# A change to a kernel

A Trainium2 kernel in Tile. Each change is traced through the code before it is run; then its result is given, and at the end why.

## The inputs

From the reference program:

~~~python
kernel_name = 'mk_adj_seq_d2_adj_512_4fa527'
~~~

The reference program's inputs, by name, type and shape:

~~~text
x: float32 [2708, 512]
adj: int32 [2708, 2708]
L0_gnn_Wq: float32 [512, 512]
L0_gnn_bq: float32 [512]
L0_gnn_Wk: float32 [512, 512]
L0_gnn_bk: float32 [512]
L0_gnn_Wv: float32 [512, 512]
L0_gnn_bv: float32 [512]
L0_gnn_Wo: float32 [512, 512]
L0_gnn_bo: float32 [512]
L0_gnn_W1: float32 [2048, 512]
L0_gnn_b1: float32 [2048]
L0_gnn_W2: float32 [512, 2048]
L0_gnn_b2: float32 [512]
L0_gnn_ln1_g: float32 [512]
L0_gnn_ln1_b: float32 [512]
L0_gnn_ln2_g: float32 [512]
L0_gnn_ln2_b: float32 [512]
L1_gnn_Wq: float32 [512, 512]
L1_gnn_bq: float32 [512]
L1_gnn_Wk: float32 [512, 512]
L1_gnn_bk: float32 [512]
L1_gnn_Wv: float32 [512, 512]
L1_gnn_bv: float32 [512]
L1_gnn_Wo: float32 [512, 512]
L1_gnn_bo: float32 [512]
L1_gnn_W1: float32 [2048, 512]
L1_gnn_b1: float32 [2048]
L1_gnn_W2: float32 [512, 2048]
L1_gnn_b2: float32 [512]
L1_gnn_ln1_g: float32 [512]
L1_gnn_ln1_b: float32 [512]
L1_gnn_ln2_g: float32 [512]
L1_gnn_ln2_b: float32 [512]
~~~

## The kernel

This version passes the check below. Parts that the changes do not touch are left out, as marked.

~~~python
from contextlib import ExitStack
import concourse.bass as bass
import concourse.tile as tile
from concourse import mybir
from concourse.masks import make_identity
from concourse._compat import with_exitstack
F32 = mybir.dt.float32
I32 = mybir.dt.int32
U16 = mybir.dt.uint16
BF16 = mybir.dt.bfloat16
AF = mybir.ActivationFunctionType
ALU = mybir.AluOpType
AX = mybir.AxisListType
PSUM = bass.MemoryType.PSUM
DRAM = bass.MemoryType.DRAM
P = 128
DM = 512
NH = 8
DK = DM // NH
FF = 2048
NC = DM // P
NP = NH // 2
NFC = FF // P
TB = 512
KB = 512
EPS = 1e-5
NEG = -1.0e9
LOWEST = -3.0e38
SAFE = 60.0
LIST = 24
SEG = 247
CAPS = (22, 14, 13, 12, 12, 11, 11, 10, 10, 9, 9, 9, 9, 8, 8, 8, 7, 7, 7, 6, 5, 3)
SLOTS = 2
QB = 3
LAG = 3
KVB = 5
CXB = 3
AHEAD = 8
XB, XBS = 256, 11
LEAD = 1.3
QT = 6
OWN = 9
EARLY = 3
PACE = (0.62, 0.72)
@with_exitstack
def by_rows(ctx: ExitStack, tc: tile.TileContext, x, xT, adj, layers, out):
    nc = tc.nc
    N = x.shape[0]
    NT = (N + P - 1) // P
    NKB = (N + KB - 1) // KB
    blocks = [(b, min(TB, N - b)) for b in range(0, N, TB)]
    const = ctx.enter_context(tc.tile_pool(name="const", bufs=1))
    big = ctx.enter_context(tc.tile_pool(name="big", bufs=1))
    dram = ctx.enter_context(tc.tile_pool(name="dram", bufs=1, space=DRAM))
    ident = const.tile([P, P], F32, name="ident")
    make_identity(nc, ident)
    mhalf = const.tile([P, 1], F32, name="mhalf")
    nc.gpsimd.memset(mhalf, -0.5)
    qT_d = dram.tile([DM, N], F32, name="qT_d")
    cT_d = dram.tile([DM, N], F32, name="cT_d")
    x1_d = dram.tile([N, DM], F32, name="x1_d")
    x1T_d = dram.tile([DM, N], F32, name="x1T_d")
    def chunked(ap):
        return ap.rearrange("(c p) n -> p c n", p=P)
    def spread(pool, vec, name):
        t = pool.tile([P, DM], F32, name=name)
        nc.sync.dma_start(out=t, in_=vec.to_broadcast([P, DM]))
        return t
    def project(w, srcT):
        kT = big.tile([P, NP, N], F32, tag="kT", name="kT")
        v = big.tile([P, NT, DM], F32, tag="v", name="v")
        with tc.tile_pool(name="pw", bufs=1) as pw, tc.tile_pool(
            name="px", bufs=3
        ) as px, tc.tile_pool(name="pp", bufs=4, space=PSUM) as pp:
            xs = {}
            def load(i):
                b, bw = blocks[i]
                xs[i] = px.tile([P, NC, TB], F32, tag="xg", name="xg")
                nc.sync.dma_start(out=xs[i][:, :, :bw], in_=chunked(srcT)[:, :, b : b + bw])
            load(0)
            wt = {}
            for n in ("Wk", "Wq", "Wv"):
                wt[n] = pw.tile([P, NC, DM], F32, tag=n, name=n)
                nc.sync.dma_start(out=wt[n], in_=chunked(w[n]))
            bk = pw.tile([P, NC], F32, name="bk")
            nc.sync.dma_start(out=bk, in_=w["bk"])
            bq = pw.tile([P, NC], F32, name="bq")
            nc.sync.dma_start(out=bq, in_=w["bq"])
            bv = spread(pw, w["bv"], "bv")
            for i, (b, bw) in enumerate(blocks):
# ... lines 91 to 93 left out
                for m in range(NC):
                    ps = pp.tile([P, TB], F32, tag="ps", name="ps")
# ... lines 96 to 106 left out
                qs = px.tile([P, NC, TB], F32, tag="qs", name="qs", bufs=2)
                for m in range(NC):
                    ps = pp.tile([P, TB], F32, tag="ps", name="ps")
# ... lines 110 to 121 left out
                for t0 in range(0, bw, P):
                    r = min(P, bw - t0)
                    ps = pp.tile([P, TB], F32, tag="ps", name="ps")
# ... lines 125 to 134 left out
    def attend(kT, v):
        with tc.tile_pool(name="aq", bufs=2) as aq, tc.tile_pool(
            name="am", bufs=2
        ) as am, tc.tile_pool(name="asc", bufs=4) as asc, tc.tile_pool(
            name="apt", bufs=6
        ) as apt, tc.tile_pool(name="asm", bufs=4) as asm, tc.tile_pool(
            name="ps_s", bufs=2, space=PSUM
        ) as ps_s, tc.tile_pool(name="ps_t", bufs=2, space=PSUM) as ps_t, tc.tile_pool(
            name="ps_c", bufs=2, space=PSUM
        ) as ps_c:
            ready = {}
            def prepare(t):
                q0, r = t * P, min(P, N - t * P)
                qt = aq.tile([P, NP, P], F32, tag="qt", name="qt")
                nc.sync.dma_start(out=qt[:, :, :r], in_=chunked(qT_d)[:, :, q0 : q0 + r])
                aj = am.tile([P, N], I32, tag="aj", name="aj", bufs=1)
                nc.sync.dma_start(out=aj[:r], in_=adj[q0 : q0 + r, :])
                mk = am.tile([P, N], F32, tag="mk", name="mk")
                nc.vector.tensor_scalar(mk[:r], aj[:r], 0.0, NEG, ALU.is_equal, ALU.mult)
                dg = asm.tile([P, P], F32, tag="dg", name="dg", bufs=1)
# ... lines 155 to 159 left out
            def scores(t, j):
                r = min(P, N - t * P)
                qt, mk = ready[t]
                s = [asc.tile([P, NT * P], F32, tag="s", name="s") for _ in range(2)]
                for a in range(2):
                    nc.gpsimd.memset(s[a][:, N:], 0.0)
                mx = asm.tile([P, 2, NKB], F32, tag="mx", name="mx")
                for c in range(NKB):
                    k0, kw = c * KB, min(KB, N - c * KB)
                    ps = ps_s.tile([P, 2, KB], F32, tag="ps", name="ps")
# ... lines 170 to 189 left out
                nm = asm.tile([P, 2], F32, tag="nm", name="nm")
                nc.vector.tensor_reduce(nm[:r], mx[:r], AX.X, ALU.max, negate=True)
                rs = asm.tile([P, 2], F32, tag="rs", name="rs")
# ... lines 193 to 200 left out
                ri = asm.tile([P, 2], F32, tag="ri", name="ri")
                nc.vector.reciprocal(ri[:r], rs[:r])
                rb = asm.tile([P, 2, DK], F32, tag="rb", name="rb")
                nc.vector.tensor_copy(rb[:r], ri[:r].unsqueeze(2).to_broadcast([r, 2, DK]))
                return s, rb
            def weigh(t, j, s, rb, ct):
                r = min(P, N - t * P)
                cp = ps_c.tile([P, P], F32, tag="cp", name="cp", bufs=1)
                rp = ps_c.tile([P, P], F32, tag="rp", name="rp", bufs=1)
                def flip(g):
                    pts = []
                    n = min(4, NT - g)
                    for a in range(2):
                        tp = ps_t.tile([P, 4, P], F32, tag="tp", name="tp")
# ... lines 215 to 220 left out
                        pt = apt.tile([P, 4, P], F32, tag="pt", name="pt")
                        if a == 0:
                            nc.vector.tensor_copy(pt[:, :n, :r], tp[:, :n, :r])
                        else:
                            nc.scalar.copy(pt[:, :n, :r], tp[:, :n, :r])
                        pts.append(pt)
# ... lines 227 to 254 left out
                rt = asm.tile([P, P], F32, tag="rt", name="rt", bufs=2)
                nc.scalar.copy(rt[:, :r], rp[:, :r])
                nc.vector.tensor_tensor(ct[:, j, :r], cp[:, :r], rt[:, :r], ALU.mult)
            def finish(t, j, s, rb, ct):
                weigh(t, j, s, rb, ct)
                if j == NP - 1:
                    q0, r = t * P, min(P, N - t * P)
                    nc.gpsimd.dma_start(out=chunked(cT_d)[:, :, q0 : q0 + r], in_=ct[:, :, :r])
            prepare(0)
            pending = None
            for t in range(NT):
                ct = aq.tile([P, NP, P], F32, tag="ct", name="ct")
# ... lines 267 to 274 left out
    def feed_forward(w, src, dst, dstT):
        w1 = big.tile([P, NC, FF], F32, tag="kT", name="w1")
        w2 = big.tile([P, NFC, DM], F32, tag="v", name="w2")
        with tc.tile_pool(name="fw", bufs=1) as fw, tc.tile_pool(
            name="fx", bufs=2
        ) as fx, tc.tile_pool(name="fh", bufs=NFC) as fh, tc.tile_pool(
            name="fs", bufs=4
        ) as fs, tc.tile_pool(name="ps_o", bufs=2, space=PSUM) as ps_o, tc.tile_pool(
            name="ps_t", bufs=2, space=PSUM
        ) as ps_t, tc.tile_pool(name="ps_f", bufs=3, space=PSUM) as ps_f:
            wo = fw.tile([P, NC, DM], F32, name="wo")
# ... lines 286 to 289 left out
            b1 = fw.tile([P, NFC], F32, name="b1")
            nc.sync.dma_start(out=b1, in_=w["b1"])
            inputs = {}
            def load(i):
                b, bw = blocks[i]
                cg = fx.tile([P, NC, TB], F32, tag="cg", name="cg")
                nc.sync.dma_start(out=cg[:, :, :bw], in_=chunked(cT_d)[:, :, b : b + bw])
                xs = []
                for t0 in range(0, bw, P):
                    r = min(P, bw - t0)
                    xt = fs.tile([P, DM], F32, tag="xt", name="xt", bufs=6)
                    nc.sync.dma_start(out=xt[:r], in_=src[b + t0 : b + t0 + r, :])
                    nc.gpsimd.tensor_tensor(xt[:r], xt[:r], bo[:r], ALU.add)
                    xs.append(xt)
                inputs[i] = (cg, xs)
# ... lines 305 to 314 left out
            def norm(z, r, gain, shift):
                st = fs.tile([P, 6], F32, tag="st", name="st")
                nc.vector.bn_stats(st[:r], z[:r])
                mv = fs.tile([P, 2], F32, tag="mv", name="mv")
                nc.vector.bn_aggr(mv[:r], st[:r])
                va = fs.tile([P, 1], F32, tag="va", name="va")
                nc.vector.tensor_scalar(va[:r], mv[:r, 1:2], EPS, None, ALU.add)
                rd = fs.tile([P, 1], F32, tag="rd", name="rd")
# ... lines 323 to 328 left out
            def flip(z, r, to, t0):
                tp = ps_t.tile([P, NC, P], F32, tag="tp", name="tp")
                for c in range(NC):
                    nc.tensor.transpose(tp[:, c, :r], z[:r, c * P : (c + 1) * P], ident[:r, :r])
                nc.scalar.copy(to[:, :, t0 : t0 + r], tp[:, :, :r])
            def after_attention(i):
# ... lines 335 to 337 left out
                for n, t0 in enumerate(range(0, bw, P)):
                    r = min(P, bw - t0)
                    ps = ps_o.tile([P, DM], F32, tag="po", name="po")
# ... lines 341 to 348 left out
                    h = fs.tile([P, DM], F32, tag="h", name="h", bufs=8)
# ... lines 350 to 353 left out
            def turn(i, hs):
                b, bw = blocks[i]
                hT = fx.tile([P, NC, TB], F32, tag="hT", name="hT")
                for n, t0 in enumerate(range(0, bw, P)):
                    r = min(P, bw - t0)
                    flip(hs[n], r, hT, t0)
                    nc.gpsimd.tensor_tensor(hs[n][:r], hs[n][:r], b2[:r], ALU.add)
                return hT
            def hidden(i, hT):
                b, bw = blocks[i]
                fts = []
                for f in range(NFC):
                    ps = ps_f.tile([P, TB], F32, tag="pf", name="pf")
# ... lines 367 to 374 left out
                    ft = fh.tile([P, TB], F32, tag="ft", name="ft")
# ... lines 376 to 378 left out
            def finish(i, hs, fts):
                b, bw = blocks[i]
                oT = None
                if dstT is not None:
                    oT = fx.tile([P, NC, TB], F32, tag="cg", name="oT")
                for n, t0 in enumerate(range(0, bw, P)):
                    r = min(P, bw - t0)
                    ps = ps_o.tile([P, DM], F32, tag="po", name="po")
# ... lines 387 to 394 left out
                    z = fs.tile([P, DM], F32, tag="z", name="z", bufs=3)
# ... lines 396 to 415 left out
    for n, w in enumerate(layers):
        last = n == len(layers) - 1
        kT, v = project(w, xT if n == 0 else x1T_d)
        attend(kT, v)
        feed_forward(w, x if n == 0 else x1_d, out if last else x1_d, None if last else x1T_d)
@with_exitstack
def by_edges(ctx: ExitStack, tc: tile.TileContext, x, xT, adj, layers, out, good):
    nc = tc.nc
    N = x.shape[0]
    NT = (N + P - 1) // P
    LW = N - (NT - 1) * P
    NL = len(layers)
# ... lines 428 to 434 left out
    const = ctx.enter_context(tc.tile_pool(name="const", bufs=1))
    dram = ctx.enter_context(tc.tile_pool(name="dram", bufs=1, space=DRAM))
    wts = ctx.enter_context(tc.tile_pool(name="wts", bufs=1))
    rows = ctx.enter_context(tc.tile_pool(name="rows", bufs=1))
    small = ctx.enter_context(tc.tile_pool(name="small", bufs=4))
    dn = ctx.enter_context(tc.tile_pool(name="dn", bufs=2))
    ps_a = ctx.enter_context(tc.tile_pool(name="ps_a", bufs=1, space=PSUM))
    ps_f = ctx.enter_context(tc.tile_pool(name="ps_f", bufs=3, space=PSUM))
    ps = ctx.enter_context(tc.tile_pool(name="ps", bufs=3, space=PSUM))
    own = {}
    at = None
    ident = const.tile([P, P], F32, name="ident")
    make_identity(nc, ident)
    ones = const.tile([P, P], F32, name="ones")
    nc.gpsimd.memset(ones, 1.0)
    mhalf = const.tile([P, 1], F32, name="mhalf")
    nc.gpsimd.memset(mhalf, -0.5)
    idx = const.tile([P, NT, LIST], I32, name="idx")
    minus = const.tile([P, NT, LIST], F32, name="minus")
    ident_i = const.tile([P, NT], I32, name="ident_i")
    flags = const.tile([P, 4 + NL], F32, name="flags")
    nc.vector.memset(flags, 1.0)
    kv_d = [dram.tile([N, 2 * DM], F32, name=f"kv_d{n}") for n in range(NL)]
    q_d = [dram.tile([N, DM], F32, name=f"q_d{n}") for n in range(NL)]
    q_own = dram.tile([N, DM], F32, name="q_own")
    zT_d = [None] + [dram.tile([NT, P, NC, P], F32, name=f"zT_d{n}") for n in range(1, NL)]
    xb_d = [None] + [dram.tile([N, DM], F32, name=f"xb_d{n}") for n in range(1, NL)]
    rec_d = dram.tile([N, 32], F32, name="rec_d")
    def chunked(ap):
        return ap.rearrange("(c p) n -> p c n", p=P)
    def matrix(w, name, tag, by=None):
        src = chunked(w[name])
        t = wts.tile([P, src.shape[1], src.shape[2]], F32, tag=tag, name=tag)
        if by:
            by.dma_start(out=t, in_=src)
            return t
        k = max(1, src.shape[1] // 4)
        for c in range(0, src.shape[1], k):
            nc.sync.dma_start(out=t[:, c : c + k, :], in_=src[:, c : c + k, :])
        return t
    def row(w, name, tag=None):
        t = rows.tile([P, DM], F32, tag=tag or name, name=name)
        nc.sync.dma_start(out=t, in_=w[name].to_broadcast([P, DM]))
        return t
    def given_column(w, name):
        t = small.tile([P, NC], F32, tag=name, name=name, bufs=1)
        nc.sync.dma_start(out=t, in_=w[name])
        return t
    def turned_row(col, name, scale):
        t = rows.tile([P, DM], F32, tag=name, name=name)
        dg = dn.tile([P, NC, P], F32, tag="row", name="dg", bufs=3)
        for c in range(NC):
            nc.vector.tensor_scalar(
                dg[:, c, :], ident, col[:, c : c + 1], scale, ALU.mult, ALU.mult
            )
        yield t
        pr = ps.tile([P, DM], F32, tag="g", name="pr")
        for c in range(NC):
            nc.tensor.matmul(pr[:, c * P : (c + 1) * P], ones, dg[:, c, :], start=True, stop=True)
        nc.vector.tensor_copy(t, pr)
    def project(xs, r, wm, name, other=False):
        o = (ps_f if other else ps).tile([P, DM], F32, tag="f" if other else "g", name=name)
        for c in range(NC):
            nc.tensor.matmul(o[:r], xs(c), wm[:, c, :], start=(c == 0), stop=(c == NC - 1))
        return o
    def finish(steps):
        for _ in steps:
            pass
    def column(w, name):
        t = small.tile([P, NC], F32, tag=name, name=name, bufs=1)
        nc.sync.dma_start(out=t, in_=w[name].rearrange("o (c p) -> p (o c)", p=P))
        return t
    def size(g):
        return min(P, N - g * P)
    def lists_of(pa):
        codes = [pa.tile([P, N], F32, tag=f"code{i}", name="code", bufs=1) for i in range(2)]
        def halves(code, kind, i):
            return code.bitcast(kind).rearrange("p (n two) -> p n two", two=2)[:, :, i]
# ... lines 513 to 520 left out
        diag = pa.tile([P, P], I32, tag="diag", name="diag", bufs=1)
        nc.gpsimd.tensor_copy(diag, ident)
        parts = [(m, min(SEG, N - m)) for m in range(0, N, SEG)]
        eighth = pa.tile([P, NT, len(parts)], F32, tag="eighth", name="eighth", bufs=1)
        nc.gpsimd.memset(eighth[:, NT - 1, :], 0.0)
        top = pa.tile([P, NT, LIST], F32, tag="top", name="top", bufs=1)
        nc.gpsimd.memset(top[:, NT - 1, :], 0.0)
        rec = pa.tile([P, NT, 32], F32, tag="rec", name="rec", bufs=1)
# ... lines 529 to 536 left out
        by = pa.tile([P, LIST], F32, tag="by", name="by", bufs=1)
# ... lines 538 to 544 left out
        tri = pa.tile([P, P], F32, tag="tri", name="tri", bufs=1)
# ... lines 546 to 554 left out
        new = pa.tile([P, NT, 32], F32, tag="new", name="new", bufs=1)
# ... lines 556 to 562 left out
        def kept():
            t, tops = full.pop(0)
            nc.gpsimd.tensor_copy(eighth[: size(t), t, :], tops[: size(t), :, 7])
        def lists(t):
            q0, r = t * P, size(t)
            aj = pa.tile([P, N], I32, tag="aj", name="aj")
# ... lines 569 to 576 left out
            tops = pa.tile([P, len(parts), 8], F32, tag="tops", name="tops", bufs=3)
# ... lines 578 to 581 left out
            for k in range(0, LIST, 8):
                nc.vector.max(out=top[:r, t, k : k + 8], in_=left[:r])
                if k + 8 < LIST:
                    cb = pa.tile([P, len(parts) * 8], F32, tag="cb", name="cb")
# ... lines 586 to 592 left out
        def counted():
            while full:
                kept()
            big = lambda name: pa.tile([P, NT, LIST], F32, tag=name, name=name, bufs=1)
# ... lines 597 to 599 left out
            count = pa.tile([P, NT], F32, tag="count", name="count", bufs=1)
# ... lines 601 to 617 left out
            a2 = pa.tile([P, 2, LIST], F32, tag="sum0", name="sum0", bufs=1)
# ... lines 619 to 625 left out
            a = pa.tile([P, LIST], F32, tag="sum1", name="sum1", bufs=1)
            nc.vector.tensor_tensor(a, a2[:, 0, :], a2[:, 1, :], ALU.add)
            run = pa.tile([P, LIST], F32, tag="run0", name="run0", bufs=1)
# ... lines 629 to 631 left out
            while step < LIST:
                nxt = pa.tile([P, LIST], F32, tag=f"run{k}", name=f"run{k}", bufs=1)
# ... lines 634 to 641 left out
            most = pa.tile([P, 1], F32, tag="most", name="most", bufs=1)
# ... lines 643 to 646 left out
        def ranked(hot, before, half):
            at = pa.tile([P, NT], F32, tag="at", name="at", bufs=1)
            for h in range(2):
                ts = slice(h * half, (h + 1) * half)
                pr = ps.tile([P, DM], F32, tag="g", name="pr")
# ... lines 652 to 673 left out
            ranks = pa.tile([P, NT], I32, tag="ranks", name="ranks", bufs=1)
# ... lines 675 to 694 left out
            for load in (back, rest):
                for move in moved:
                    tc.add_manual_dep(
# ... lines 698 to 705 left out
        def listed():
            nc.vector.tensor_scalar(idx, new[:, :, :LIST], 1.0, 1.0, ALU.max, ALU.subtract)
            nc.vector.tensor_scalar(minus, new[:, :, :LIST], 0.0, NEG, ALU.is_equal, ALU.mult)
        return lists, counted, ranked, listed
    def first(w, meanwhile):
        xg = []
        def load():
            i = len(xg)
            b = i % XBS * XB
            bw = min(XB, N - b)
            t = wts.tile([P, NC, XB], F32, tag=f"w1_{5 + i % 3}", name="xg")
            nc.sync.dma_start(out=t[:, :, :bw], in_=chunked(xT)[:, :, b : b + bw])
            xg.append(t)
        def tokens(t, again):
            i, c0 = t * P // XB, t * P % XB
            if c0 == 0 and len(xg) < 2 * XBS:
                load()
            xs = xg[i + again * XBS]
            return lambda c: xs[:, c, c0 : c0 + size(t)]
# ... lines 725 to 730 left out
        pa = tc.tile_pool(name="pa", bufs=2)
        lists, counted, ranked, listed = lists_of(pa.__enter__())
        done, before = 0, None
        for t in range(NT):
            r = size(t)
            xs = tokens(t, 0)
            kv = wts.tile([P, 2 * DM], F32, tag=f"w2_{5 + t % 3}", name="kvs")
# ... lines 738 to 763 left out
    def first_queries(bq, wq, listed, pa, tokens, meanwhile):
# ... lines 765 to 767 left out
        def written():
            t, qs = made.pop(0)
            if t + 2 < NT:
                out = q_d[0][t * P : (t + 2) * P, :].rearrange("(two p) c -> p two c", p=P)
                nc.sync.dma_start(out=out, in_=qs)
                return
            for i in range(2):
                r = size(t + i)
                nc.sync.dma_start(out=q_d[0][(t + i) * P : (t + i) * P + r, :], in_=qs[:r, i])
        for t in range(NT):
# ... lines 778 to 781 left out
            if t % 2 == 0:
                qs = wts.tile([P, 2, DM], F32, tag=f"w2_{5 + t // 2 % 3}", name="qs")
# ... lines 784 to 787 left out
            if t == OWN - 1:
                listed()
                pa.__exit__(None, None, None)
                at = ctx.enter_context(tc.tile_pool(name="at", bufs=2))
                for g in blocks[0]:
                    own[g] = at.tile([P, DM], F32, tag="q", name="q", bufs=QB)
                to = dict(own)
                next(ahead)
            if t in (OWN, OWN + 2):
                k = (t - OWN) // 2
                zTs = [turned_own(g, xr) for g, xr in zip(blocks[k], xrs)]
                for g, xr, zT in zip(blocks[k], xrs, zTs):
                    own_query(g, zT, to.get(g, xr), bq, wq)
                    advance(0.5)
                xrs = [own_rows(g) for g in blocks[1]] if k == 0 else []
            meanwhile(t)
        while made:
            written()
    def own_rows(g):
        r = size(g)
        xr = dn.tile([P, DM], F32, tag="row", name="xr", bufs=3)
        gather(xr[:r], x, ident_i[:r, g : g + 1])
        return xr
    def turned_own(g, xr):
        zT = dn.tile([P, NC, P], F32, tag="cT", name="zT", bufs=3)
        flip(xr, size(g), zT[:, :, : size(g)])
        return zT
    def own_query(g, zT, to, bq, wq):
        r = size(g)
        q = project(lambda c: zT[:, c, :r], r, wq, "q")
        nc.vector.scalar_tensor_tensor(to[:r], q[:r], DK**-0.5, bq[:r], ALU.mult, ALU.add)
        if g in blocks[1]:
            nc.sync.dma_start(out=q_own[g * P : g * P + r, :], in_=to[:r])
    def checked():
        sc = at.tile([P, LIST, NH], F32, tag="sc", name="checks", bufs=2)
        sc = sc.rearrange("p s h -> p (s h)")
        longer, most, least = sc[:, :NT], sc[:, NT : NT + 1], sc[:, NT + 1 : NT + 3]
        nc.vector.memset(least, 0.0)
        for g in range(NT):
            nc.gpsimd.tensor_copy(longer[:, g : g + 1], minus[:, g, CAPS[g] : CAPS[g] + 1])
        nc.vector.tensor_reduce(most, longer, AX.X, ALU.max)
        nc.vector.tensor_scalar(flags[:, 1:2], most, 0.0, None, ALU.is_lt)
        nc.vector.tensor_reduce(least[:, 0:1], minus[:, : NT - 1, 0], AX.X, ALU.min)
        nc.vector.tensor_copy(least[:LW, 1:2], minus[:LW, NT - 1, 0:1])
        nc.vector.tensor_scalar(flags[:, 2:4], least, 0.0, None, ALU.is_equal)
    def fetch(n, to, table, g):
        r = size(g)
        if n == 0:
            gather(to[:r], table, ident_i[:r, g : g + 1])
        else:
            nc.sync.dma_start(out=to[:r], in_=table[g * P : g * P + r, :])
    def gather(to, table, s):
        nc.gpsimd.indirect_dma_start(
            out=to,
            out_offset=None,
            in_=table[:, :],
            in_offset=bass.IndirectOffsetOnAxis(ap=s, axis=0),
            bounds_check=N - 1,
            oob_is_err=False,
        )
    def asked(n, g):
        r = size(g)
        if g in own:
            return own.pop(g)
        q = at.tile([P, DM], F32, tag="q", name="q", bufs=QB)
        if n == 0 and g not in blocks[1]:
            gather(q[:r], q_d[0], ident_i[:r, g : g + 1])
        else:
            table = q_own if n == 0 else q_d[n]
            nc.sync.dma_start(out=q[:r], in_=table[g * P : g * P + r, :])
        return q
    def chunks_of(g):
        S = CAPS[g]
        k = (S + SLOTS - 1) // SLOTS
        cuts = [-(-S * i // k) for i in range(k + 1)]
        return [(g, a, b - a) for a, b in zip(cuts, cuts[1:])]
    class Tile:
        def __init__(self, g, q):
            self.g, self.r, self.q = g, size(g), q
            self.sc = at.tile([P, LIST, NH], F32, tag="sc", name="sc", bufs=2)
            self.p = at.tile([P, LIST, NH], F32, tag="p", name="p", bufs=2)
            self.acc = None
# ... lines 870 to 883 left out
        def weigh(self, kv, s0, c):
            r, g, p = self.r, self.g, self.p
            if s0 == 0:
                self.acc = at.tile([P, SLOTS, DM], F32, tag="acc", name="acc", bufs=2)
                self.wide = c
            for s in range(s0, s0 + c):
                nc.scalar.activation(
                    p[:r, s, :], self.sc[:r, s, :], AF.Exp, bias=minus[:r, g, s : s + 1]
                )
            to = self.acc[:r] if s0 == 0 else kv[:r, :, DM:]
            for i in range(1, c):
                for h in range(NH):
# ... lines 896 to 912 left out
        def sums(self, peak):
# ... lines 914 to 927 left out
            su = small.tile([P, NH], F32, tag="su", name="su")
# ... lines 929 to 933 left out
        def divided(self):
            r = self.r
            cx = at.tile([P, DM], F32, tag="cx", name="cx", bufs=CXB)
            for h in range(NH):
                hd = slice(h * DK, (h + 1) * DK)
                nc.scalar.activation(
                    cx[:r, hd], self.acc[:r, 0, hd], AF.Copy, scale=self.su[:r, h : h + 1]
                )
            return cx
    def loads(n):
        ready = []
        for g, s0, c in (chunk for g in order for chunk in chunks_of(g)):
            r = size(g)
            kv = at.tile([P, SLOTS, 2 * DM], F32, tag="kv", name="kv", bufs=KVB)
            for s in range(s0, s0 + c):
                gather(kv[:r, s - s0, :], kv_d[n], idx[:r, g, s : s + 1])
            ready.append(kv)
            if len(ready) > EARLY:
                yield ready.pop(0)
        yield from ready
    def norm(z, r, gain, shift):
        st = small.tile([P, 6], F32, tag="st", name="st")
        nc.vector.bn_stats(st[:r], z[:r])
        mv = small.tile([P, 2], F32, tag="mv", name="mv")
        nc.vector.bn_aggr(mv[:r], st[:r])
        va = small.tile([P, 1], F32, tag="va", name="va")
        nc.vector.tensor_scalar(va[:r], mv[:r, 1:2], EPS, None, ALU.add)
        rd = small.tile([P, 1], F32, tag="rd", name="rd")
# ... lines 962 to 966 left out
    def flip(z, r, to, shift=None):
        tp = ps.tile([P, NC, P], F32, tag="g", name="tp")
        for c in range(NC):
            nc.tensor.transpose(tp[:, c, :r], z[:r, c * P : (c + 1) * P], ident[:r, :r])
        if shift is None:
            nc.scalar.copy(to, tp[:, :, :r])
            return
        for c in range(NC):
            nc.scalar.activation(
                to[:, c, :], tp[:, c, :r], AF.Identity, bias=shift[:, c : c + 1]
            )
    class Layer:
        def __init__(self, n, w):
            self.n, self.w, self.w1, self.w2, self.due = n, w, [], [], None
        def load_first(self):
            w = self.w
            self.wo = matrix(w, "Wo", "wo")
            self.bv = column(w, "bv")
            if self.n == 0:
                self.bo = row(w, "bo")
            self.g1 = row(w, "ln1_g")
            self.nb2 = column(w, "b2")
            nc.vector.tensor_scalar(self.nb2, self.nb2, -1.0, None, ALU.mult)
            self.b1 = small.tile([P, NFC], F32, tag="b1", name="b1", bufs=2)
            nc.sync.dma_start(out=self.b1, in_=w["b1"])
        def load_w1(self, j, by=nc.sync):
            t = wts.tile([P, NC, 2 * P], F32, tag=f"w1_{j}", name="w1")
            by.dma_start(
                out=t, in_=chunked(self.w["W1"])[:, :, 2 * P * j : 2 * P * (j + 1)]
            )
            self.w1.append(t)
        def load_w2(self, j, by=nc.sync):
            t = wts.tile([P, 2, DM], F32, tag=f"w2_{j}", name="w2")
            by.dma_start(out=t, in_=chunked(self.w["W2"])[:, 2 * j : 2 * j + 2, :])
            self.w2.append(t)
        def load_second(self, part, temp):
            w = self.w
            def sum_of(one, tag, other):
                t, u = row(w, one, tag), temp()
                nc.sync.dma_start(out=u, in_=other.to_broadcast([P, DM]))
                nc.vector.tensor_tensor(t, t, u, ALU.add)
                return t
            if not part:
                self.e1b2 = sum_of("ln1_b", "e1b2", w["b2"])
                return
            self.g2 = row(w, "ln2_g")
            if self.n == NL - 1:
                self.e2 = row(w, "ln2_b", "e2")
            else:
                self.e2 = sum_of("ln2_b", "e2", layers[self.n + 1]["bo"])
        def load_next(self):
            nxt = layers[self.n + 1]
            self.cols = given_column(nxt, "bq"), given_column(nxt, "bk")
            self.nbo = column(nxt, "bo")
            nc.vector.tensor_scalar(self.nbo, self.nbo, -1.0, None, ALU.mult)
        def preloaded(self, tiles, temp):
            places = []
            for _ in range(2):
                both = at.tile([P, SLOTS, DM], F32, tag="acc", name="zTs", bufs=2)
                places += [both[:, i] for i in range(SLOTS)]
            places += [at.tile([P, DM], F32, tag="cx", name="zTs", bufs=CXB) for _ in range(CXB)]
            places.append(temp())
            places = [place.rearrange("p (c t) -> p c t", c=NC) for place in places]
            for g, place in zip(tiles, places):
                nc.sync.dma_start(out=place, in_=zT_d[self.n][g])
            return list(zip(tiles, places))
        def queries(self, tiles):
            zTs = []
            for i in range(len(tiles) + 1):
                while len(zTs) < min(i + 3, len(tiles)):
                    zT = dn.tile([P, NC, P], F32, tag="cT", name="zT", bufs=3)
                    nc.sync.dma_start(out=zT, in_=zT_d[self.n][tiles[len(zTs)]])
                    zTs.append(zT)
                yield
                if i < len(tiles):
                    self.query(tiles[i], zTs[i])
            self.kept()
            yield
        def query(self, g, zT):
            r = size(g)
            q = project(lambda c: zT[:, c, :r], r, self.wq, "q")
            qs = dn.tile([P, DM], F32, tag="row", name="qs", bufs=3)
            nc.vector.scalar_tensor_tensor(
                qs[:r], q[:r], DK**-0.5, self.bq[:r], ALU.mult, ALU.add
            )
            self.kept()
            self.due = (g, qs)
        def kept(self):
            if self.due:
                g, qs = self.due
                r = size(g)
                nc.sync.dma_start(out=q_d[self.n][g * P : g * P + r, :], in_=qs[:r])
            self.due = None
        def attended(self, block, got):
            cTs, hs = [], []
            for g in block:
                r = size(g)
                cx = got.pop(g)
                cT = dn.tile([P, NC, P], F32, tag="cT", name="cT", bufs=3)
                flip(cx, r, cT[:, :, :r], self.bv)
                xb = dn.tile([P, DM], F32, tag="row", name="xb", bufs=3)
                fetch(self.n, xb, x if self.n == 0 else xb_d[self.n], g)
                cTs.append((g, r, cT, xb))
            yield
            for g, r, cT, xb in cTs:
                o = project(lambda c: cT[:, c, :r], r, self.wo, "o")
                h = dn.tile([P, DM], F32, tag="h", name="h", bufs=4)
                nc.vector.tensor_tensor(h[:r], o[:r], xb[:r], ALU.add)
                if self.n == 0:
                    nc.vector.tensor_tensor(h[:r], h[:r], self.bo[:r], ALU.add)
                norm(h, r, self.g1, self.e1b2)
                hs.append(h)
                yield
            yield hs
        def turned(self, block, hs):
            hT = dn.tile([P, NC, 2 * P], F32, tag="hT", name="hT", bufs=1)
            c0 = 0
            for g, h in zip(block, hs):
                r = size(g)
                flip(h, r, hT[:, :, c0 : c0 + r], self.nb2)
                c0 += r
            return hT
        def feed_forward(self, block, hs, hT):
            w = sum(size(g) for g in block)
            accs = [ps_a.tile([P, DM], F32, tag=f"a{i}", name=f"a{i}") for i in range(len(block))]
            fts = []
            def second(f, only=None):
                c0 = 0
                for g, a in zip(block, accs):
                    r = size(g)
                    if only not in (None, g):
                        c0 += r
                        continue
                    nc.tensor.matmul(
                        a[:r],
                        fts[f][:, c0 : c0 + r],
                        self.w2[f // 2][:, f % 2, :],
                        start=(f == 0),
                        stop=(f == NFC - 1),
                    )
                    c0 += r
            for f in range(NFC):
                pf = ps_f.tile([P, DM], F32, tag="f", name="pf")
                for c in range(NC):
                    nc.tensor.matmul(
                        pf[:, :w],
                        self.w1[f // 2][:, c, f % 2 * P : f % 2 * P + P],
                        hT[:, c, :w],
                        start=(c == 0),
                        stop=(c == NC - 1),
                    )
                ft = dn.tile([P, 2 * P], F32, tag="ft", name="ft", bufs=4)
                nc.scalar.activation(ft[:, :w], pf[:, :w], AF.Relu, bias=self.b1[:, f : f + 1])
                fts.append(ft)
                if f >= LAG:
                    second(f - LAG)
                yield None
            for g in block:
                for f in range(NFC - LAG, NFC):
                    second(f, g)
            zs = []
            for g, a, h in zip(block, accs, hs):
                r = size(g)
                z = h
                nc.vector.tensor_tensor(z[:r], a[:r], h[:r], ALU.add)
                norm(z, r, self.g2, self.e2)
                if self.n == NL - 1:
                    nc.gpsimd.indirect_dma_start(
                        out=out,
                        out_offset=bass.IndirectOffsetOnAxis(ap=ident_i[:r, g : g + 1], axis=0),
                        in_=z[:r],
                        in_offset=None,
                        bounds_check=N - 1,
                        oob_is_err=False,
                    )
                zs.append(z)
            yield zs
        def keys_values(self, block, zs):
            n = self.n + 1
            kvs = at.tile([P, SLOTS, 2 * DM], F32, tag="kv", name="kvs", bufs=KVB)
            zTs = []
            for g, z in zip(block, zs):
                r = size(g)
                zT = dn.tile([P, NC, P], F32, tag="cT", name="zT", bufs=3)
                if r < P:
                    nc.gpsimd.memset(zT, 0.0)
                flip(z, r, zT[:, :, :r], self.nbo)
                zTs.append(zT)
            yield
            for i, (g, z, zT) in enumerate(zip(block, zs, zTs)):
                r = size(g)
                kv = kvs[:, i, :]
                k = project(lambda c: zT[:, c, :r], r, self.kv[0], "k")
                nc.vector.tensor_tensor(kv[:r, :DM], k[:r], self.bk[:r], ALU.add)
                v = project(lambda c: zT[:, c, :r], r, self.kv[1], "v")
                nc.scalar.copy(kv[:r, DM:], v[:r])
                nc.sync.dma_start(out=zT_d[n][g], in_=zT)
                nc.sync.dma_start(out=xb_d[n][g * P : g * P + r, :], in_=z[:r])
                yield
            for i, g in enumerate(block):
                r = size(g)
                nc.gpsimd.indirect_dma_start(
                    out=kv_d[n][:, :],
                    out_offset=bass.IndirectOffsetOnAxis(ap=ident_i[:r, g : g + 1], axis=0),
                    in_=kvs[:r, i, :],
                    in_offset=None,
                    bounds_check=N - 1,
                    oob_is_err=False,
                )
            yield
    now = Layer(0, layers[0])
    blocks = [(NT - 1, NT - 2), (NT - 3, NT - 4)] + [
        (i, NT - 5 - i) for i in (*range(8, 5, -1), *range(6))
    ]
    NB = len(blocks)
    order = [g for block in blocks for g in block]
    def attend(n, got):
        peak = small.tile([P, NT], F32, tag="peak", name="peak", bufs=1)
        nc.vector.memset(peak, 0.0)
        loaded = loads(n)
        steps = []
        for g in order:
            cuts = chunks_of(g)
            steps += [(g, s0, c, i, i + 1 == len(cuts)) for i, (_, s0, c) in enumerate(cuts)]
            if g == order[1]:
                steps += [None] * 3
        steps += [None] * 3
        kv = next(loaded)
        yield 0.0
        q = asked(n, order[0])
        done = [None] * 3
        for k, step in enumerate(steps):
            if step:
                g, s0, c, i, last = step
                if i == 0:
                    t = Tile(g, q)
                if k > 0:
                    kv = next(loaded)
                t.weights(kv, s0, c)
                if i == 1 and g != order[-1]:
                    q = asked(n, order[order.index(g) + 1])
                done.append((t, kv, s0, c, last))
            else:
                done.append(None)
            t3, t2, t1 = done[-4:-1]
            if t1:
                t1[0].weigh(*t1[1:4])
            if t2 and t2[-1]:
                t2[0].sums(peak)
            if t3 and t3[-1]:
                got[t3[0].g] = t3[0].divided()
            yield c / SLOTS if step else 0.2
        nc.vector.tensor_reduce(flags[:, 4 + n : 5 + n], peak, AX.X, ALU.max)
        nc.vector.tensor_scalar(
            flags[:, 4 + n : 5 + n], flags[:, 4 + n : 5 + n], SAFE, None, ALU.is_le
        )
    credit = 0.0
    def advance(more):
        nonlocal credit
        credit = min(credit + more, 1.5)
        while credit > 0 and len(got) < CXB - 1:
            cost = next(ahead, None)
            if cost is None:
                break
            credit -= cost
    def through(k):
        while blocks[k][-1] not in got:
            next(ahead)
    got = {}
    ahead = attend(0, got)
    early = {}
    def beside_keys(t):
        if t == NT - 5:
            now.load_first()
        if t > NT - 3:
            now.load_second(t + 2 - NT, temp)
            now.load_w1(t + 2 - NT)
            now.load_w2(t + 2 - NT)
    def beside_queries(t):
        if len(now.w2) < 5:
            now.load_w1(len(now.w1), nc.scalar)
            now.load_w2(len(now.w2), nc.scalar)
        if t > OWN:
            advance(1.0 if t < NT - 6 else 0.6)
        if t == NT - 6:
            through(0)
            early[0] = now.attended(blocks[0], got)
            next(early[0])
        if t == NT - 5:
            for _ in blocks[0]:
                next(early[0])
    def temp():
        return dn.tile([P, DM], F32, tag="h", name="temp", bufs=4)
    with tc.manual_schedule(engines={mybir.EngineType.Pool}):
        made = first(layers[0], beside_keys)
        with tc.manual_schedule(engines={mybir.EngineType.DVE}):
            first_queries(*made, beside_queries)
    for j in range(len(now.w1), NFC // 2):
        now.load_w1(j)
        now.load_w2(j)
    behind, pool = None, []
    for n in range(NL):
        last = n == NL - 1
        nxt = None if last else Layer(n + 1, layers[n + 1])
        if n > 0:
            streamed = now.queries(order[8 : 2 * AHEAD])
            got = {}
            ahead = attend(n, got)
            with tc.manual_schedule(engines={mybir.EngineType.DVE}):
                for _ in range(2):
                    now.query(*pool.pop(0))
                next(ahead)
                next(streamed)
                while pool:
                    advance(1.0)
                    now.query(*pool.pop(0))
                for i in range(2 * AHEAD - 10):
                    advance(1.0 if i < 3 else 0.4)
                    next(streamed)
                through(0)
                early[n] = now.attended(blocks[0], got)
                next(early[n])
                for _ in blocks[0]:
                    next(early[n])
                finish(streamed)
            now.load_w2(NFC // 2 - 1)
        *_, hs = early[n]
        hT = now.turned(blocks[0], hs)
        turning = projecting = None
        for k, block in enumerate(blocks):
            more = k + 1 < NB
            asking = iter(())
            if n > 0 and k + AHEAD < NB:
                asking = now.queries(blocks[k + AHEAD])
            for f, zs in enumerate(now.feed_forward(block, hs, hT)):
                if f == NFC:
                    break
                if f in (5, 6) and behind:
                    next(behind)
                    if f == 6:
                        for _ in behind:
                            advance(1.0)
                        behind = None
                if more and f == 10:
                    through(k + 1)
                    projecting = now.attended(blocks[k + 1], got)
                    next(projecting)
                if more and f == 11:
                    for hs_next in projecting:
                        advance(0.5 if k else 0.0)
                advance(PACE[n] if k else 1.1 if f < 10 else 0.4)
                if f in (0, 3, 7, 9):
                    next(asking, None)
                if more and f == NFC - 1:
                    finish(asking)
                    hT = now.turned(blocks[k + 1], hs_next)
                if n > 0 and (k, f) == (0, 2):
                    now.load_second(1, temp)
                if not last:
                    if (k, f) == (0, 10):
                        now.load_next()
                        now.kv = [matrix(nxt.w, "Wk", "wk", nc.scalar)]
                    if (k, f) == (0, 13):
                        now.kv.append(matrix(nxt.w, "Wv", "wv", nc.scalar))
                    if (k, f) == (3, 2):
                        now.wq = matrix(nxt.w, "Wq", "wq")
                    if f == 1 and k in (1, 3):
                        i, name, scale = (1, "bk", 1.0) if k == 1 else (0, "bq", DK**-0.5)
                        turning = turned_row(now.cols[i], name, scale)
                        rows_of = now if k == 1 else nxt
                        setattr(rows_of, name, next(turning))
                    if f == 3 and k in (1, 3):
                        finish(turning)
                if not last and not more:
                    if f % 2:
                        nxt.load_w1(f // 2)
                        if f > 2:
                            nxt.load_w2(f // 2 - 1)
                    if f == 6:
                        nxt.load_first()
                        nxt.load_second(0, temp)
                    if f == 7:
                        finish(ahead)
                        pool += nxt.preloaded(order[:8], temp)
            if not last:
                behind = now.keys_values(block, zs)
            if more:
                hs = hs_next
        finish(ahead)
        if last:
            checked()
        else:
            nxt.wq = now.wq
            for _ in range(2):
                nxt.query(*pool.pop(0))
            nxt.kept()
            for g in order[:2]:
                own[g] = asked(n + 1, g)
            finish(behind)
            behind = None
            now = nxt
    held = small.tile([P, 1], F32, tag="held", name="held", bufs=1)
    nc.vector.tensor_reduce(held, flags, AX.X, ALU.min)
    pr = ps.tile([P, DM], F32, tag="g", name="pr")
    nc.tensor.matmul(pr[:1, :1], ones[:, :1], held, start=True, stop=True)
    nc.vector.tensor_copy(good, pr[:1, :1])
def gnn_transformer(tc: tile.TileContext, x, xT, adj, layers, out):
    nc = tc.nc
    with tc.tile_pool(name="result", bufs=1) as result:
        good = result.tile([1, 1], F32, name="good")
        by_edges(tc, x, xT, adj, layers, out, good)
        redo = result.tile([1, 1], I32, name="redo")
        nc.vector.tensor_scalar(redo, good, P - 0.5, None, ALU.is_lt)
        again = nc.values_load(redo[0:1, 0:1], min_val=0, max_val=1)
        with tc.If(again > 0):
            by_rows(tc, x, xT, adj, layers, out)
_MATRICES = ("Wq", "Wk", "Wv", "Wo", "W1", "W2")
_COLUMNS = ("bq", "bk", "b1")
_ROWS = ("bv", "bo", "b2", "ln1_g", "ln1_b", "ln2_g", "ln2_b")
def kernel(**inputs):
    import numpy as _np
    import concourse.bacc as _bacc
    import concourse.tile as _tile
    from concourse import mybir as _mybir
    from concourse.bass_utils import run_bass_kernel_spmd as _run
    nc = _bacc.Bacc("TRN2", target_bir_lowering=False, num_devices=1)
    arrays = {}
    def given(name, a):
        a = _np.ascontiguousarray(a)
        arrays[name] = a
        return nc.dram_tensor(name, a.shape, _mybir.dt.from_np(a.dtype), kind="ExternalInput").ap()
    x = _np.asarray(inputs["x"])
    xa, xTa = given("in_x", x), given("in_xT", x.T)
    adj = given("in_adj", _np.asarray(inputs["adj"]))
    layers = []
    for n in range(2):
        w = {}
        for k in _MATRICES:
            w[k] = given(f"in_{n}_{k}", _np.asarray(inputs[f"L{n}_gnn_{k}"]).T)
        for k in _COLUMNS:
            w[k] = given(f"in_{n}_{k}", _np.asarray(inputs[f"L{n}_gnn_{k}"]).reshape(-1, 128).T)
        for k in _ROWS:
            w[k] = given(f"in_{n}_{k}", _np.asarray(inputs[f"L{n}_gnn_{k}"]).reshape(1, -1))
        layers.append(w)
    out = nc.dram_tensor("out_0", x.shape, _mybir.dt.float32, kind="ExternalOutput").ap()
    with _tile.TileContext(nc) as tc:
        gnn_transformer(tc, xa, xTa, adj, layers, out)
    r = _run(nc, [arrays], core_ids=[0])
    return r.results[0]["out_0"]
~~~

## The check

Each version is built for the chip and then run in the instruction-level simulator with its race detector on. The run must end, and the outputs must be finite and agree with the reference within bounds. A version can fail by a data race, a semaphore race, a deadlock, NaN or inf, wrong values, a read of memory that it has not written, or a refusal by the build. The simulator fills memory that was never written with NaN and refuses most reads of bytes that still belong to an earlier tile. Tile gives a tile its slot at its first write; tiles of one tag take their slots in the order in which the code first writes them, while other ready work may be reordered; a deadlock over slots is found when the kernel is built.

## Change 1, to the kernel above

~~~diff
--- before.py
+++ after.py
@@ -1247,12 +1247,12 @@
             now.load_w1(len(now.w1), nc.scalar)
             now.load_w2(len(now.w2), nc.scalar)
         if t > OWN:
-            advance(1.0 if t < NT - 6 else 0.6)
-        if t == NT - 6:
+            advance(1.0 if t < NT - 7 else 0.45)
+        if t == NT - 7:
             through(0)
             early[0] = now.attended(blocks[0], got)
             next(early[0])
-        if t == NT - 5:
+        if t == NT - 6:
             for _ in blocks[0]:
                 next(early[0])
     def temp():
~~~

### Trace

1. The diff has one hunk, in `beside_queries(t)`. The credit line changes from 1.0 below `NT - 6`, else 0.6, to 1.0 below `NT - 7`, else 0.45. The block with `through(0)`, `now.attended(blocks[0], got)` and one `next` moves from `t == NT - 6` to `t == NT - 7`. The block draining `early[0]` twice moves from `NT - 5` to `NT - 6`. Tags touched by the moved calls: "cT", "row" and "h" in `dn`, "g" in `ps`, "cx" in `at`, and the small norm tiles. No shape or index expression changes.

2. Size of NT. `CAPS` has 22 entries, and `CAPS[g]` is indexed for g in range(NT). `blocks` is (NT-1,NT-2), (NT-3,NT-4), then (i, NT-5-i) for i in 8,7,6,0..5. With NT = 22, i = 8 pairs with 9, 0 with 17, giving 22 distinct tiles. So NT = 22: the moved trips are t = 15 (formerly 16) and t = 16 (formerly 17). OWN = 9, so the changed `advance` call runs from t = 10.

3. Is `ahead` started, and are its operands ready, by t = 15? At t = OWN-1 = 8, `listed()` writes `idx` and `minus`, `at` opens, `own[g]` gets tiles for 21 and 20, and `next(ahead)` runs. At t = 9, `own_query` writes both `own` tiles; at t = 11, those of block 1, stored to `q_own`. All precede t = 15.

4. Does `through(0)` reach an end? It pulls `next(ahead)` until tile 20 is in `got`. Tile 21 has CAPS 3, cuts into 2 chunks; tile 20 has CAPS 5, 3 chunks. After `order[1]` three None steps follow. The initial yield is 0.0, then 5 chunk steps and 3 empty ones. `t3` is `done[-4]`, so tile 20's last chunk at k = 4 is divided at k = 7. That is the last None, so `through(0)` needs yields only to k = 7.

5. How many steps have run by then? With 1.0 per call from t = 10 to 14, plus two 0.5 calls at t = 9 and two at t = 11, credit totals about 7. Chunk costs are 1 or 0.5: tile 21 cuts 0,2,3 giving c 2,1; tile 20 cuts 0,2,4,5 giving 2,2,1. Costs sum 4.0, plus 0.6 for the empties. The block can therefore already be finished before t = 15; if not, `through` finishes it. `advance` stops at `len(got) < CXB - 1` = 2, so once 21 and 20 are both in `got`, further steps halt until `attended` pops them.

6. Could `cx`, with 3 slots, jam? Before `attended`, `got` holds 2. The first `next(early[0])` pops both and flips them; releases of these `cx` slots follow the flips, traced before any later `divided`. Popping one trip earlier frees slots sooner.

7. Slots in "cT" and "row", 3 each. `attended` allocates two "cT" and two "row" at t = 15 and their readers at t = 16. Who writes these tags between? `own_rows` and `turned_own` use them at t = 9 and 11 (rows for block 1 are loaded at t = 9). Formerly at 16 and 17; at 15 and 16 no printed use of either tag intervenes. `turned_row` uses "row" too; in `first`/`first_queries` its calls are in left-out lines, but `bq` is needed at t = 9 already, so that use precedes.

8. "h" has 4 buffers: `temp` tiles come from `load_second(part, temp)` at `t > NT - 3` of the keys loop, two of them, consumed by their adds. `attended` then takes two. These hold until `feed_forward` of block 0. No further "h" demand falls in the query loop printed.

9. Are `wo`, `bv`, `bo`, `g1`, `e1b2` loaded before t = 15? `load_first` runs in `beside_keys` at t = 17 of the keys loop, and `load_second(0)` at t = 20 writes `e1b2`. Both precede all queries. `fetch` with n = 0 uses `ident_i`, the same gather `own_rows` did at t = 8 or 9.

10. Does the manual DVE and Pool order create a cycle? At t = 15, the Pool queue gains two `x` gathers, and at t = 16 DVE gains the adds and norms. Their producers are gathers of `kv_d[0]`, PE flips and the `wo` projection, none waiting on later queries of t ≥ 16: only tiles 21 and 20, whose q come from `own`. What of other tiles asked early? `asked(0, g)` for g outside block 1 gathers `q_d[0]`, which needs every `q_d[0]` row written.

11. How far does `ahead` run in the query loop now? The first such ask occurs at `i == 1` of tile 18 (order[3]), asking for tile order[4] = 8. Earlier pop at t = 15 lets `advance` resume: 0.45 at t = 15 is called before the pop, so resumption is at t = 16..21, six calls, 2.7 in all; credit kept at the stop is capped at 1.5. Formerly the resumption was at 17..21, five calls of 0.6, 3.0. Total new at most 4.2 against 4.5.

12. Costs after: tile 19, CAPS[19] = 6, three chunks of 2, cost 3.0; tile 18, CAPS 7, four chunks 0,2,4,6,7, wait for correction below.

13. Correcting step 12's cuts: -(-7i//4) gives 0,2,4,6,7, costs 1,1,1,0.5. The `i == 1` step of tile 18 is the fifth chunk, begun when credit above 0 remains after 4.0. With 4.2 that is reachable; with 4.5 it was reachable before as well. Then the `q_d[0]` gather would be traced before the last `written()`, reading rows of `q_d[0]` for scattered `ident_i`.

14. Is that bound real? At t = 14, after the stop, `advance` sets credit to min(credit + 1.0, 1.5) and the loop is skipped, so credit reaches 1.5 at saturation. At t = 15, still 1.5. At t = 16: min(1.95, 1.5) = 1.5, so the cap eats the 0.45. Spending 1.0 twice leaves -0.5. t = 17: -0.05, no step. t = 18: 0.4, one step, -0.6. t = 19: -0.15. t = 20: 0.3, one step, -0.7. t = 21: -0.25. Four chunks: tile 19 and the first of tile 18, so no `i == 1` of 18. `got` gains nothing beyond the limit, and the `q_d[0]` ask stays after the loop.

15. Old course for comparison: t = 17 two steps to -0.5; 18: 0.1, one, -0.9; 19: -0.3; 20: 0.3, one, -0.7; 21: -0.1. Also four chunks. The two versions leave the same position in `ahead`, so the later loops match up to a credit of -0.25 against -0.1.

16. Does that difference hurt later? In the first feed_forward, f < 10 adds 1.1; at f = 0 credit is 0.85 against 1.0, one step either way. `through(k + 1)` forces needed tiles at f = 10 regardless, so `got` is always filled.

17. Weighing: the riskiest new access is the earlier `attended` on block 0, closed by `through(0)` and by `own` supplying both q tiles. The `q_d[0]` gather stays behind the last `written()`. No fault follows from the printed lines; left-out lines of `first_queries` keep some doubt over PSUM "g" and DVE order. Forecast: a pass.

Verdict before the run: it passes the check (chance of passing: 83 in 100).

### Result

The version passed the check. It also gave the right result on a Trainium2 chip.

## Why change 1 passed

A near version produced NaN or inf:

~~~text
NonfiniteError: q_d0_103 has 11264 nan elements, 17.1875% of the runs that the gather moves
~~~

From that version to this one:

~~~diff
--- before.py
+++ after.py
@@ -1237,5 +1237,5 @@
     early = {}
     def beside_keys(t):
-        if t == NT - 6:
+        if t == NT - 5:
             now.load_first()
         if t > NT - 3:
@@ -1248,5 +1248,5 @@
             now.load_w2(len(now.w2), nc.scalar)
         if t > OWN:
-            advance(1.0 if t < NT - 7 else 0.6)
+            advance(1.0 if t < NT - 7 else 0.45)
         if t == NT - 7:
             through(0)
~~~

The weak place is the first query gather in `asked`: `gather(q[:r], q_d[0], ident_i[:r, g : g + 1])`. It takes scattered rows, so it must be traced after the last `written()`, which runs in `while made:` behind the loop. A read traced earlier gets no dependency on later writes.

That gather comes at `i == 1` of tile 18, for tile 8: the fifth chunk after `attended` empties `got`. Credit then stands at 1.5, by `credit = min(credit + more, 1.5)`. With 0.45, the end-of-call credits at t = 16 to 21 are -0.5, -0.05, -0.6, -0.15, -0.7, -0.25. That is four chunks: three of tile 19 and one of tile 18.

With the near version's 0.6 they run -0.5, -0.9, -0.3, -0.7, -0.1, and at t = 21 credit is 0.5, so a fifth chunk is pulled while rows of `q_d[0]` are still unwritten. Its message fits: 11264 / 512 = 22 rows, and 22 / 128 = 17.1875% of one 128-row gather of `q_d0`. The `advance` hunk therefore decides it. The kernel before the change also used 0.6, but resumed at t = 17 and stopped at four chunks. The rule comes from the code's trace order and the message.

The trace in hindsight. The forecast was right, and for the real cause. Step 14 decided it: the cap eats the 0.45 of t = 15 and of t = 16, so only four chunks run before the loop ends. Step 15 gives the same four for the earlier kernel, and the recount agrees.

Step 13 is false: "With 4.2 that is reachable; with 4.5 it was reachable before as well". With the cap, neither reaches the fifth chunk; steps 14 and 15 put this right. Step 11's "at most" totals of 4.2 and 4.5 left out that cap.

Step 9's "at t = 8 or 9" is in part a guess, since the first `xrs` is in left-out lines; only block 1's `own_rows` at t = 9 is printed. Step 7's remark on `turned_row` also rests on them. The pass settles the doubt over PSUM "g" and DVE order for this version.

To carry over. When a credit that paces work pulled ahead is retuned or its gate moved, replay it trip by trip with its cap, and check that the first read of a scattered table is still traced after the table's last write.
